# A change to a kernel

A Trainium2 kernel in raw Bass. Each change is traced through the code before it is run; then its result is given, and at the end why.

## The kernel

This version passes the check below. Parts that the changes do not touch are left out, as marked.

~~~python
import concourse.bass as bass
from concourse import mybir
from contextlib import ExitStack
def build(nc, x, src, dst, etype, ew, w0, bias0, gate_w, gate_b, w1, w3, w2, bases, w_comp, bias1, wf, out):
    fp32, bf16, i32, u32 = mybir.dt.float32, mybir.dt.bfloat16, mybir.dt.int32, mybir.dt.uint32
    f32r = mybir.dt.float32r
    ALU = mybir.AluOpType
    ACT = mybir.ActivationFunctionType
    AX = mybir.AxisListType.X
    P = 128
    N, D = x.shape
    T = N // P
    K = D // P
    EDGES = src.shape[0]
    EC = EDGES // P
    E, _, M = w1.shape
    MC = M // P
    R, B = w_comp.shape
    NBIN = wf.shape[0]
    G, TOPG, TOPK, SCALE = 8, 4, 8, 2.5
    GE = E // G
    EPS = 1e-5
    BINS = [-1.5, -1.0, -0.5, 0.0, 0.5, 1.0, 1.5]
    W = 64
    NS = 8
    PR = 4
    HALF = NS // 2
    ROUNDS = E // 2 // PR
    U = K * D
    NP = E // 2
    NOVMAX = 32
    NEG, TAKEN = -1.0e30, -3.0e30
    CELLS = N * N
    ROWS = CELLS + P
    table = nc.dram_tensor("cell_table", [ROWS, B], fp32, kind="Internal").ap()
    ctx = ExitStack()
    with ctx:
        def sb(name, shape, dt=fp32):
            return ctx.enter_context(nc.sbuf_tensor(name, shape, dt))
        def sem(name):
            return ctx.enter_context(nc.semaphore(name))
        ring13 = sb("ring13", [P, NS, U])
        with nc.sbuf_tensor("ring2", [P, NS, M * D // P], fp32) as ring2:
            pass
        wsp = sb("split_units", [P, 2, 2, U], f32r)
        cellw = sb("split_cells", [P, 2, 2, T * N], f32r)
        fr = sb("split_arena", [P, 6144], f32r)
        extra = sb("extra", [P, EDGES])
        areg = sb("areg", [P, EDGES])
        pa = sb("pair_arena", [P, 5121 + 1024])
        xcur = sb("xcur", [P, T, D])
# ... lines 52 to 54 left out
        before = sb("before", [P, P])
# ... lines 56 to 67 left out
        warm = sb("warm", [P, 1])
        src_i = sb("src_i", [P, EC], i32)
        dst_i = sb("dst_i", [P, EC], i32)
        srcf = sb("srcf", [P, EC])
        dstf = sb("dstf", [P, EC])
        key = sb("key", [P, EC])
        ew_sb = sb("ew_sb", [P, EC])
        wc_sb = sb("wc_sb", [R, B])
        wcb = sb("wcomp_thirds", [R, 3, B], bf16)
        coef = sb("coef", [P, EC, B])
        csum = coef
        idx = sb("idx", [P, EC], u32)
        idx_now = sb("idx_now", [P, 1], u32)
        csum_now = sb("csum_now", [P, B])
        waiter = sb("waiter", [P, 1])
        gateb_sb = sb("gateb_sb", [P, E])
        gT = sb("gT", [P, K, E])
        sel = sb("sel", [P, T, E])
        gw = sb("gw", [P, T, E])
        rankm = sb("rankm", [P, T, E])
        gsc = sb("gsc", [P, T, 16])
        v8 = sb("v8", [P, T, 8])
        grep = sb("grep", [P, T, 16])
        gmask = sb("gmask", [P, T, G])
        gpen = sb("gpen", [P, T, G])
        den = sb("den", [P, T])
# ... lines 94 to 112 left out
        NH = EC // 2
# ... lines 114 to 123 left out
        atab = areg[:, 0:T * N * B].rearrange("p (t d b) -> p t d b", t=T, b=B)
        zero = pa[:, 0:ROWS * B // P // 8]
# ... lines 126 to 143 left out
        hb = pa[:, 3073:4609].bitcast(bf16).rearrange("p (i t d) -> p i t d", i=3, t=T)
        h_r = extra[:, 0:T * D].rearrange("p (t d) -> p t d", t=T)
        xw = pa[:, 1792:2048].rearrange("p (k s) -> p k s", k=K)
        hw = pa[:, 2048:2176].rearrange("p (m s) -> p m s", m=MC)
        PTw = pa[:, 2304:2560]
        yw = pa[:, 2560:3072]
        PT = fr[:, 3840:4352].rearrange("p (u t s) -> p u t s", u=2, t=T)
        yy = fr[:, 4352:5376].rearrange("p (h d) -> p h d", h=2)
        zz = fr[:, 0:4096].rearrange("p (u h k n) -> p u h k n", u=2, h=2, k=K)
        mrow = extra[:, 0:NBIN * N].rearrange("p (b n) -> p b n", b=NBIN)
        yb = fr[:, 0:4096].rearrange("p (u h t d) -> p u h t d", u=2, h=2, t=T)
        def cells(part, b):
            return cellw[:, part, b % 2].rearrange("p (t d) -> p t d", t=T)
        hT3 = fr[:, 4096:6144].rearrange("p (h k n) -> p h k n", h=2, k=K)
        ps = ctx.enter_context(nc.psum_tensor("ps", [P, 8, 512], fp32))
        s_x, s_w0, s_edges, s_ew, s_wc, s_rel = (sem(n) for n in (
            "x_loaded", "w0_loaded", "edges_loaded", "ew_loaded", "wcomp_loaded", "relations_loaded"))
        s_gate, s_gateb, s_b0, s_b1 = (sem(n) for n in ("gate_loaded", "gateb_loaded", "bias0_loaded", "bias1_loaded"))
        s_up13 = [sem(f"w13_pair{i}_loaded") for i in range(HALF)]
        s_down2 = [sem(f"w2_pair{i}_loaded") for i in range(HALF)]
        s_mat = [sem(f"matrix{i}_loaded") for i in range(NS)]
        s_zeroset, s_zeroed, s_cellsum, s_scat, s_atab = (sem(n) for n in (
            "zero_set", "table_zeroed", "cell_sums_made", "scattered", "table_loaded"))
        s_const, s_dve, s_pool = sem("constants_made"), sem("dve_chain"), sem("pool_chain")
        s_key, s_onehot, s_keyrow, s_keyrow_sb, s_eq, s_relh = (sem(n) for n in (
            "key_made", "onehots_made", "keyrow_done", "keyrow_copied", "equalities_made", "relation_onehot_made"))
        s_coefps, s_coef, s_csps = sem("coef_product"), sem("coef_made"), sem("cellsum_product")
        s_adj, s_T0, s_T0sb, s_o0, s_h1, s_hT, s_hTsb = (sem(n) for n in (
            "adj_made", "adj_h_product", "adj_h_copied", "gcn_product", "h1_made", "hT_done", "hT_copied"))
        s_gT, s_gTsb, s_logit, s_score, s_sel, s_rank, s_route, s_ovtab = (sem(n) for n in (
            "gateT_done", "gateT_copied", "logits_done", "scores_made", "selected", "ranks_done", "routed", "overflow_listed"))
        s_P, s_xgp, s_xg, s_PTp, s_PT = (sem(n) for n in (
            "onehot_made", "gather_done", "gathered_copied", "PT_and_slot_weight_product", "PT_copied"))
        s_uhi, s_ulo, s_uused, s_up, s_used = (sem(n) for n in (
            "matrix_hi", "matrix_lo", "matrices_used", "up_done", "down_done"))
        s_sg, s_hid, s_T, s_hidT, s_gsp, s_gs = (sem(n) for n in (
            "silu_made", "hidden_made", "hidden_transposed", "hiddenT_copied", "slot_weight_product", "slot_weight"))
        s_yh, s_yl, s_comb, s_h1st, s_rest, s_hb, s_ovd = (sem(n) for n in (
            "y_hi", "y_lo", "combined", "thirds_act", "rests_pool", "h_thirds_made", "overflow_diag"))
        s_wcb = sem("wcomp_thirds_made")
        s_mrow_sb, s_hml, s_h0 = sem("mask_rows_copied"), sem("masked_lo_made"), sem("h0_made")
        s_now = sem("chunk_in_place")
        s_alo_first, s_mrow_first, s_hml_first = (sem(n) for n in (
            "first_cells_lo", "first_mask_rows_in_sbuf", "first_masked_lo"))
        s_ahi, s_alo, s_h2T, s_h2Tsb, s_rel_out, s_bin_out = (sem(n) for n in (
            "cells_hi", "cells_lo", "h2T_done", "h2T_copied", "relational_sum_done", "binned_sum_done"))
        s_ohread, s_y0, s_y0sb, s_lk, s_lkT, s_y0d = (sem(n) for n in (
            "onehots_read", "xw_product", "xw_copied", "links_copied", "links_transposed", "xw_scaled"))
        o_w, o_P, o_xgp, o_xg, o_gs, o_PT, o_up, o_silu, o_hh, o_T, o_Tc, o_down, o_y, o_done = (
            sem("over_" + n) for n in ("loaded", "onehot", "gather", "xg_copied", "slot_weight", "PT_copied", "up",
                                       "silu", "hidden", "transposed", "hiddenT_copied", "down", "y_copied", "done"))
        s_h2, s_cused, s_yzhi, s_yzlo, s_h3, s_h3T, s_h3Tsb = (sem(n) for n in (
# ... lines 196 to 201 left out
        def _(sp):
            sp.dma_start(xcur[:, :, :], x.rearrange("(t p) d -> p t d", p=P)).then_inc(s_x, 16)
            sp.dma_start(w0_sb, w0.rearrange("(p k) o -> p k o", k=K)).then_inc(s_w0, 16)
            def load_13(q, j):
                for i in range(2):
                    one = bass.ds(2 * q + i, 1)
                    slot = 2 * j + i
                    sp.dma_start(ring13[:, slot, 0:U // 2],
                                 w1[one].rearrange("a (p k) m -> p (a k m)", k=K)).then_inc(s_up13[j], 16)
                    sp.dma_start(ring13[:, slot, U // 2:U],
                                 w3[one].rearrange("a (p k) m -> p (a k m)", k=K)).then_inc(s_up13[j], 16)
            def load_2(q, j):
                for i in range(2):
                    sp.dma_start(ring2[:, 2 * j + i, :],
                                 w2[bass.ds(2 * q + i, 1)].rearrange("a (p k) m -> p (a k m)", k=MC)).then_inc(s_down2[j], 16)
            for q in range(HALF):
                load_13(q, q)
                load_2(q, q)
            with sp.Fori(1, ROUNDS) as r:
                for j in range(HALF):
                    sp.wait_ge(s_up, r * HALF - HALF + j + 1)
                    load_13(r * HALF + j, j)
                    sp.wait_ge(s_used, r * HALF - HALF + j + 1)
                    load_2(r * HALF + j, j)
            def load_matrix(b):
                of = bases[b] if b < B else wf[b - B]
                for half in range(2):
                    cols = slice(half * U // 2, (half + 1) * U // 2)
                    sp.dma_start(ring13[:, b % NS, cols],
                                 of.rearrange("(p k) o -> p (k o)", k=K)[:, cols]).then_inc(s_mat[b % NS], 16)
            for b in range(NS):
                sp.wait_ge(s_up, NP - HALF + b // 2 + 1)
                load_matrix(b)
            sp.wait_ge(s_ovtab, 1)
            nov = sp.value_load(ov_i[0:1, NOVMAX:NOVMAX + 1], min_val=0, max_val=NOVMAX - 1)
            with sp.If(nov > 0):
                with sp.Fori(0, nov) as v:
                    one = bass.ds(sp.value_load(ov_i[0:1, bass.ds(v, 1)], min_val=0, max_val=E - 1), 1)
                    sp.wait_ge(o_done, v + 1)
                    sp.dma_start(extra[:, 0:1024], w1[one].rearrange("a (p k) m -> p (a k m)", k=K)).then_inc(o_w, 16)
                    sp.dma_start(extra[:, 1024:2048], w3[one].rearrange("a (p k) m -> p (a k m)", k=K)).then_inc(o_w, 16)
                    sp.dma_start(extra[:, 2048:3072], w2[one].rearrange("a (p k) m -> p (a k m)", k=MC)).then_inc(o_w, 16)
            for b in range(NS, B + NBIN):
                sp.wait_ge(s_ulo, 2 * (b - NS) + 2)
                load_matrix(b)
            for t in range(T):
                sp.wait_ge(s_fin, t + 1)
                sp.dma_start(out[t * P:(t + 1) * P, :], xcur[:, t, :]).then_inc(s_out, 16)
            sp.wait_ge(s_out, 16 * T)
        @block.gpsimd
        def _(pool):
            gp = nc.gpsimd
            chain = [0]
            def link(ins):
                chain[0] += 1
                ins.then_inc(s_pool, 1)
                pool.wait_ge(s_pool, chain[0])
            gp.iota(iota_n[:, :], [[1, N]], base=0, channel_multiplier=0, allow_small_or_imprecise_dtypes=True)
            gp.iota(iota_w[:, :], [[1, W]], base=0, channel_multiplier=0, allow_small_or_imprecise_dtypes=True)
            gp.iota(spare[:, :], [[1, 1]], base=CELLS, channel_multiplier=1, allow_small_or_imprecise_dtypes=True)
            gp.iota(pidx[:, :], [[1, 1]], base=0, channel_multiplier=1, allow_small_or_imprecise_dtypes=True)
            gp.memset(gsc[:, :, :], NEG)
            for i, edge in enumerate(BINS):
                gp.memset(bins[:, i + 1:i + 2], edge)
            link(gp.memset(ones[:, :], 1.0))
            gp.memset(onesb[:, :], 1.0)
            gp.affine_select(out=ident[:, :], in_=ones[:, :], compare_op=ALU.is_equal, fill=0.0, base=0,
                             pattern=[[-1, P]], channel_multiplier=1)
            gp.affine_select(out=before[:, :], in_=ones[:, :], compare_op=ALU.is_gt, fill=0.0, base=0,
                             pattern=[[1, P]], channel_multiplier=-1).then_inc(s_const, 1)
            pool.wait_ge(s_const, 1)
            gp.tensor_copy(identb[:, :], ident[:, :]).then_inc(s_const, 1)
            gp.memset(zero, 0.0).then_inc(s_zeroset, 1)
            pool.wait_ge(s_rel, 16)
            pool.wait_ge(s_const, 1)
            gp.tensor_scalar(relh, rel_i, pidx[0:R, 0:1], None, ALU.is_equal).then_inc(s_relh, 1)
            pool.wait_ge(s_ohread, EC)
            pool.wait_ge(s_h1, 1)
            pool.wait_ge(s_h1st, 1)
            gp.tensor_tensor(h_r, h[:, :, :], hb[:, 0], ALU.subtract).then_inc(s_rest, 1)
            pool.wait_ge(s_h1st, 2)
            gp.tensor_tensor(h_r, h_r, hb[:, 1], ALU.subtract).then_inc(s_rest, 1)
            pool.wait_ge(s_hb, 1)
            for c in range(EC):
                if c % 4 == 0:
                    pool.wait_ge(s_keyrow_sb, c // 4 + 1)
                last = gp.tensor_scalar(eq[:, c, :], keyrow[:, c, :], key[:, c:c + 1], None, ALU.is_equal)
            link(last)
            gp.tensor_tensor(eqb, eq, before[:, :].unsqueeze(1).to_broadcast([P, EC, P]),
                             ALU.mult).then_inc(s_eq, 1)
            pool.wait_ge(s_zeroed, 128)
            pool.wait_ge(s_cellsum, 1)
            link(gp.tensor_scalar(isdup[:, :], dup[:, :], 0.0, None, ALU.is_gt))
            link(gp.tensor_scalar(idxf[:, :], key[:, :], spare[:, 0:1], None, ALU.subtract))
            link(gp.tensor_tensor(idxf[:, :], idxf[:, :], isdup[:, :], ALU.mult))
            link(gp.tensor_tensor(idxf[:, :], key[:, :], idxf[:, :], ALU.subtract))
            link(gp.tensor_copy(idx[:, :], idxf[:, :]))
            def scatter(c, one):
                if not (isinstance(c, int) and c == 0):
                    pool.wait_ge(s_scat, 16 * c)
                gp.tensor_copy(idx_now[:, :], idx[:, one])
                gp.tensor_copy(csum_now[:, :], csum[:, one, :].rearrange("p c b -> p (c b)")).then_inc(s_now, 1)
                pool.wait_ge(s_now, c + 1)
                gp.tensor_tensor(waiter[:, :], spare[:, :], spare[:, :], ALU.add)
                gp.indirect_dma_start(out=table, out_offset=bass.IndirectOffsetOnAxis(ap=idx_now[:, :], axis=0),
                                      in_=csum_now[:, :], in_offset=None, compute_op=ALU.add).then_inc(s_scat, 16)
            scatter(0, slice(0, 1))
            with pool.Fori(1, EC) as c:
                scatter(c, bass.ds(c, 1))
            pool.wait_ge(s_scat, 16 * EC)
            pool.dma_start(areg[:, 0:T * N * B].rearrange("p (t r) -> p t r", t=T),
                           table[0:CELLS, :].rearrange("(t p d) b -> p t (d b)", t=T, p=P)).then_inc(s_atab, 16)
            pool.wait_ge(s_ahi, 1)
            pool.wait_ge(s_atab, 16)
            gp.tensor_tensor(cells(1, 0), atab[:, :, :, 0], cells(0, 0).bitcast(fp32), ALU.subtract).then_inc(s_alo_first, 1)
            pool.wait_ge(s_h3Tsb, 2)
            pool.wait_ge(s_mrow_first, 1)
            for b in range(1, NBIN):
                if b >= 2:
                    pool.wait_ge(s_mrow_sb, b // 2)
                if b >= 2:
                    pool.wait_ge(s_uused, B + b - 1)
                gp.tensor_tensor(zz[:, b % 2, 1], hT3[:, 1].bitcast(fp32),
                                 mrow[:, b, :].unsqueeze(1).to_broadcast([P, K, N]), ALU.mult).then_inc(s_hml, 1)
        @block.scalar
        def _(act):
            sc = nc.scalar
            ints = "(p c) -> p c"
# ... lines 330 to 336 left out
            act.dma_start(bias0_sb, bias0.rearrange("(a e) -> a e", a=1).broadcast_to([P, D])).then_inc(s_b0, 16)
            act.dma_start(bias1_sb[:, :], bias1.rearrange("(a e) -> a e", a=1).broadcast_to([P, D])).then_inc(s_b1, 16)
            act.wait_ge(s_const, 1)
            sc.activation(den[:, 0:1], ones[:, 0:1], ACT.Sigmoid)
            act.wait_ge(s_T0, 1)
            sc.copy(hT[:, :, :], ps[:, 6:8, :].rearrange("p a (k n) -> p (a k) n", k=2)).then_inc(s_T0sb, 1)
            act.wait_ge(s_gT, 1)
            sc.copy(gT[:, :, :], ps[:, 4, 0:K * E].rearrange("p (k e) -> p k e", k=K)).then_inc(s_gTsb, 1)
            for t in range(T):
                act.wait_ge(s_y0, t + 1)
                sc.copy(y0[:, t, :], ps[:, t, :]).then_inc(s_y0sb, 1)
            act.wait_ge(s_zeroset, 1)
            tz = table.rearrange("(p r) b -> p (r b)", p=P)
            q = ROWS * B // P // 8
            for i in range(8):
                act.dma_start(tz[:, i * q:(i + 1) * q], zero).then_inc(s_zeroed, 16)
            for g in range((EC + 3) // 4):
                n = min(4, EC - 4 * g)
                act.wait_ge(s_keyrow, g + 1)
                sc.copy(areg[:, g * 512:g * 512 + n * P], ps[:, g % 2, 0:n * P]).then_inc(s_keyrow_sb, 1)
            act.wait_ge(s_h1, 1)
            sc.copy(hb[:, 0], h[:, :, :]).then_inc(s_h1st, 1)
            act.wait_ge(s_hT, 1)
            sc.copy(hT[:, 0:2, :], ps[:, 2, :].rearrange("p (k n) -> p k n", k=2)).then_inc(s_hTsb, 1)
            act.wait_ge(s_logit, 1)
            sc.activation(scores[:, :, :], ps[:, 4, 0:T * E].rearrange("p (t e) -> p t e", t=T),
                          ACT.Sigmoid).then_inc(s_score, 1)
            act.wait_ge(s_rest, 1)
# ... lines 365 to 367 left out
            def gathered(p, u):
                act.wait_ge(s_xgp, p + 1)
                sc.copy(xg[:, u], ps[:, 0, :].rearrange("p (k s) -> p k s", k=K)).then_inc(s_xg, 1)
            def y_hi(p):
                act.wait_ge(s_used, p + 1)
                sc.copy(yy[:, 0, :], ps[:, 4, :]).then_inc(s_yh, 1)
            def pair(p, u, first=False, last=False):
                act.wait_ge(s_up, p + 1)
                sc.activation(sg, ps[:, 2 + u, 0:M], ACT.Silu).then_inc(s_sg, 1)
                if not first:
                    y_hi(p - 1)
                if not last:
                    gathered(p + 1, 1 - u)
                act.wait_ge(s_T, p + 1)
                sc.copy(hidT, ps[:, 1, 0:MC * P].rearrange("p (m s) -> p m s", m=MC)).then_inc(s_hidT, 1)
            def cells_hi(b):
                if b >= 2:
                    act.wait_ge(s_cused, b - 1)
                sc.copy(cells(0, b), atab[:, :, :, b]).then_inc(s_ahi, 1)
            gathered(0, 0)
            sc.activation(warm[:, :], ones[:, 0:1], ACT.Silu)
            for j in range(PR):
                pair(j, j % 2, first=j == 0)
            with act.Fori(1, ROUNDS - 1) as r:
                for j in range(PR):
                    pair(r * PR + j, j % 2)
            for j in range(PR):
                pair((ROUNDS - 1) * PR + j, j % 2, last=j == PR - 1)
            def matrix_hi(b):
                act.wait_ge(s_mat[b % NS], 32 * (b // NS + 1))
                if b < 2:
                    act.wait_ge(s_used, NP - 2 + 2 * b)
                else:
                    act.wait_ge(s_uused, b - 1)
                for half in range(2):
                    c = slice(half * U // 2, (half + 1) * U // 2)
                    sc.copy(wsp[:, b % 2, 0, c], ring13[:, b % NS, c]).then_inc(s_uhi, 1)
            matrix_hi(0)
            y_hi(NP - 1)
# ... lines 407 to 409 left out
            act.wait_ge(s_comb, NP)
            with act.If(nov > 0):
                with act.Fori(0, nov) as v:
                    act.wait_ge(o_xgp, v + 1)
                    sc.copy(xw, ps[:, 0, 0:K * W].rearrange("p (k s) -> p k s", k=K)).then_inc(o_xg, 1)
# ... lines 415 to 419 left out
            def split_next(b):
                if b + 2 < B + NBIN:
                    matrix_hi(b + 2)
            act.wait_ge(s_h2T, 1)
            sc.copy(hT3[:, 0], ps[:, 6:8, :].rearrange("p a (k n) -> p (a k) n", k=2)).then_inc(s_h2Tsb, 1)
            def based_hi(b):
                act.wait_ge(s_uused, b + 1)
                if b >= 2:
                    act.wait_ge(s_cused, b - 1)
                sc.copy(yb[:, b % 2, 0], ps[:, 2 * (b % 2):2 * (b % 2) + 2, :]).then_inc(s_yzhi, 1)
            for b in range(B):
                based_hi(b)
                split_next(b)
                if b == 1:
                    act.wait_ge(s_atab, 16)
                    cells_hi(0)
                    cells_hi(1)
                if 1 <= b < B - 1:
                    cells_hi(b + 1)
            act.wait_ge(s_h3T, 1)
            sc.copy(hT3[:, 0], ps[:, 4:6, :].rearrange("p a (k n) -> p (a k) n", k=2)).then_inc(s_h3Tsb, 1)
            for g in range(1, NBIN // 2):
                act.wait_ge(s_mrow, 2 * g + 2)
                sc.copy(mrow[:, 2 * g:2 * g + 2, :], ps[:, g, :].rearrange("p (b n) -> p b n", b=2)).then_inc(s_mrow_sb, 1)
            for b in range(B, B + NBIN):
                split_next(b)
        @block.vector
        def _(dve):
            v_ = nc.vector
            chain = [0]
            def link(ins):
                chain[0] += 1
                ins.then_inc(s_dve, 1)
                dve.wait_ge(s_dve, chain[0])
            def matrix_lo(b):
                for half in range(2):
                    c = slice(half * U // 2, (half + 1) * U // 2)
                    dve.wait_ge(s_uhi, 2 * b + half + 1)
                    v_.tensor_tensor(wsp[:, b % 2, 1, c], ring13[:, b % NS, c], wsp[:, b % 2, 0, c].bitcast(fp32),
                                     ALU.subtract).then_inc(s_ulo, 1)
            def rsqrt(out_, in_, add):
                link(v_.tensor_scalar(nw_v[:, :], in_, add, None, ALU.add))
                link(v_.tensor_scalar(nw_i[:, :], nw_v[:, :].bitcast(i32), 1, None, ALU.logical_shift_right))
                link(v_.tensor_scalar(out_.bitcast(i32), nw_i[:, :], -1.0, float(0x5F3759DF), ALU.mult, ALU.add))
                for _ in range(3):
                    link(v_.scalar_tensor_tensor(out=nw_t[:, :], in0=out_, scalar=-0.5, in1=nw_v[:, :],
                                                 op0=ALU.mult, op1=ALU.mult))
                    link(v_.tensor_tensor(nw_t[:, :], nw_t[:, :], out_, ALU.mult))
                    link(v_.scalar_tensor_tensor(out=out_, in0=nw_t[:, :], scalar=1.5, in1=out_,
                                                 op0=ALU.add, op1=ALU.mult))
            def norm_stats(begun=False):
                if not begun:
                    for t in range(T):
                        link(v_.bn_stats(stats[:, t, :], xcur[:, t, :]))
                for t in range(T):
                    link(v_.bn_aggr(mv[:, t, :], stats[:, t, :]))
                rsqrt(rstd[:, :], mv[:, :, 1], EPS)
# ... lines 477 to 485 left out
            v_.scalar_tensor_tensor(out=key[:, :], in0=srcf[:, :], scalar=float(N), in1=dstf[:, :],
                                    op0=ALU.mult, op1=ALU.add).then_inc(s_key, 1)
            dve.wait_ge(s_const, 1)
            def onehots(c, one, j, first=False):
                if not first:
                    dve.wait_ge(s_ohread, c - NH + 1)
                v_.tensor_scalar(S1[:, j, :], iota_n[:, :], srcf[:, one], None, ALU.is_equal)
                v_.tensor_scalar(D1[:, j, :], iota_n[:, :], dstf[:, one], None, ALU.is_equal).then_inc(s_onehot, 1)
            for j in range(NH):
                onehots(j, slice(j, j + 1), j, first=True)
# ... lines 496 to 520 left out
            for t in range(T):
                v_.tensor_scalar(y0[:, t, :], y0[:, t, :], dinv[:, t:t + 1], None, ALU.mult).then_inc(s_y0d, 1)
            for t in range(T):
                dve.wait_ge(s_o0, t + 1)
# ... lines 525 to 550 left out
            for t in range(T):
                link(v_.match_replace(out=grep[:, t, :], in_to_replace=v8[:, t, :], in_values=gsc[:, t, :],
                                      imm_value=TAKEN))
            link(v_.tensor_scalar(gmask[:, :, :], grep[:, :, 0:G], 2 * NEG, None, ALU.is_lt))
            link(v_.tensor_scalar(gpen[:, :, :], gmask[:, :, :], 1.0, -NEG, ALU.subtract, ALU.mult))
            sv = s[:, :, :].rearrange("p t (g e) -> p (t g) e", g=G)
            gmv = gmask[:, :, :].rearrange("p t g -> p (t g)").unsqueeze(2).to_broadcast([P, T * G, GE])
            gpv = gpen[:, :, :].rearrange("p t g -> p (t g)").unsqueeze(2).to_broadcast([P, T * G, GE])
            link(v_.tensor_tensor(sv, sv, gmv, ALU.mult))
            link(v_.tensor_tensor(sv, sv, gpv, ALU.add))
            for t in range(T):
                link(v_.max(v8[:, t, :], s[:, t, :]))
                link(v_.match_replace(out=rep[:, t, :], in_to_replace=v8[:, t, :], in_values=s[:, t, :],
                                      imm_value=TAKEN))
            v_.tensor_scalar(sel[:, :, :], rep[:, :, :], 2 * NEG, None, ALU.is_lt).then_inc(s_sel, 1)
            dve.wait_ge(s_sel, 1)
            link(v_.tensor_tensor(gw[:, :, :], scores[:, :, :], sel[:, :, :], ALU.mult))
            link(v_.tensor_reduce(den[:, :], gw[:, :, :], AX, ALU.add))
            link(v_.reciprocal(den[:, :], den[:, :]))
            for t in range(T):
                link(v_.tensor_scalar(gw[:, t, :], gw[:, t, :], den[:, t:t + 1], SCALE, ALU.mult, ALU.mult))
            dve.wait_ge(s_rank, 1)
            link(v_.scalar_tensor_tensor(out=rankm[:, :, :], in0=ps[:, 5, 0:T * E].rearrange("p (t e) -> p t e", t=T),
                                         scalar=1.0, in1=sel[:, :, :], op0=ALU.add, op1=ALU.mult))
            link(v_.tensor_scalar(rankm[:, :, :], rankm[:, :, :], -1.0, None, ALU.add))
            iota_b = iota_w[:, :].unsqueeze(1).to_broadcast([P, 2, W])
            def make_onehots(p, u):
                for t in range(T):
                    ranks = rankm[:, t, bass.ds(2 * p, 2)].unsqueeze(2).to_broadcast([P, 2, W])
                    last = v_.tensor_tensor(Pb[:, u, t].rearrange("p (i s) -> p i s", i=2), iota_b, ranks, ALU.is_equal)
                last.then_inc(s_P, 1)
            dve.wait_ge(s_zeroed, 128)
            make_onehots(0, 0)
            make_onehots(1, 1)
            link(v_.tensor_copy(gwb[:, :, :, 0], gw[:, :, :]))
            link(v_.tensor_tensor(gw_r[:, :, :], gw[:, :, :], gwb[:, :, :, 0], ALU.subtract))
            link(v_.tensor_copy(gwb[:, :, :, 1], gw_r[:, :, :]))
            link(v_.tensor_tensor(gw_r[:, :, :], gw_r[:, :, :], gwb[:, :, :, 1], ALU.subtract))
            v_.tensor_copy(gwb[:, :, :, 2], gw_r[:, :, :]).then_inc(s_route, 1)
            v_.tensor_copy(cnt[:, :], ps[:, 5, T * E:T * E + E]).then_inc(s_sel, 1)
            GS = T * P
            def slot_weights(p):
                for i in range(2):
                    rows = slice(i * W, (i + 1) * W)
                    last = v_.tensor_reduce(gs[rows, :], ps[rows, 5, GS + 3 * i:GS + 3 * i + 3], AX, ALU.add)
                last.then_inc(s_gs, 1)
            def y_lo(p):
                dve.wait_ge(s_yh, p + 1)
                v_.tensor_tensor(yy[:, 1, :], ps[:, 4, :], yy[:, 0, :].bitcast(fp32), ALU.subtract).then_inc(s_yl, 1)
            def edge_sums_out():
                dve.wait_ge(s_csps, 1)
                v_.tensor_copy(dup[:, :], ps[:, 5, EC * B:EC * (B + 1)])
                v_.tensor_copy(csum[:, :, :], ps[:, 5, 0:EC * B].rearrange("p (c b) -> p c b", b=B)).then_inc(s_cellsum, 1)
                o = EC * (B + 1)
                v_.tensor_copy(ov_i[:, 0:NOVMAX], ps[:, 5, o:o + NOVMAX])
                v_.tensor_copy(ov_k[:, :], ps[:, 5, o + NOVMAX:o + 2 * NOVMAX]).then_inc(o_done, 1)
                v_.tensor_copy(ov_i[:, NOVMAX:NOVMAX + 1], oincl[:, E - 1:E]).then_inc(s_ovtab, 1)
            def pair(p, u, first=False, last=False, edges=False, ahead=True):
                dve.wait_ge(s_gs, p + 1)
                dve.wait_ge(s_sg, p + 1)
                v_.scalar_tensor_tensor(out=hid, in0=ps[:, 2 + u, M:2 * M], scalar=gs[:, 0:1], in1=sg,
                                        op0=ALU.mult, op1=ALU.mult).then_inc(s_hid, 1)
                if edges:
                    edge_sums_out()
                if not first:
                    y_lo(p - 1)
                dve.wait_ge(s_PTp, p + 1)
                if not last:
                    slot_weights(p + 1)
                v_.tensor_copy(PT[:, u], ps[:, 5, 0:T * P].rearrange("p (t s) -> p t s", t=T)).then_inc(s_PT, 1)
                if ahead:
                    make_onehots(p + 2, u)
            def list_windows():
# ... lines 624 to 636 left out
                v_.tensor_scalar(ov_d[:, 0:NOVMAX], ident[:, 0:NOVMAX], ov_e[:, 0:1], None, ALU.mult)
                v_.tensor_scalar(ov_d[:, NOVMAX:], ident[:, 0:NOVMAX], ov_m[:, 0:1], None, ALU.mult).then_inc(s_ovd, 1)
                dve.wait_ge(s_coef, 1)
                link(v_.tensor_copy(coef3[:, :, 0, :], coef[:, :, :]))
# ... lines 641 to 652 left out
            for j in range(PR):
                pair((ROUNDS - 1) * PR + j, j % 2, last=j == PR - 1, ahead=j < PR - 2)
            def cells_lo(b):
                dve.wait_ge(s_ahi, b + 1)
                v_.tensor_tensor(cells(1, b), atab[:, :, :, b], cells(0, b).bitcast(fp32), ALU.subtract).then_inc(s_alo, 1)
            matrix_lo(0)
            y_lo(NP - 1)
# ... lines 660 to 663 left out
            with dve.If(nov > 0):
                with dve.Fori(0, nov) as v:
# ... lines 666 to 671 left out
                    dve.wait_ge(o_xgp, v + 1)
                    v_.tensor_reduce(gs[0:W, :], ps[0:W, 1, MC * P:MC * P + 3], AX, ALU.add).then_inc(o_gs, 1)
                    dve.wait_ge(o_gs, v + 1)
                    dve.wait_ge(o_silu, v + 1)
# ... lines 676 to 681 left out
            for t in range(T):
                link(v_.tensor_tensor(xcur[:, t, :], xcur[:, t, :], ps[:, 6 + t, :], ALU.add))
            norm_stats()
            for t in range(T):
                v_.tensor_scalar(h[:, t, :], xcur[:, t, :], mv[:, t, 0:1], rstd[:, t:t + 1],
                                 ALU.subtract, ALU.mult).then_inc(s_h2, 1)
            dve.wait_ge(s_h2Tsb, 1)
            v_.tensor_tensor(hT3[:, 1], ps[:, 6:8, :].rearrange("p a (k n) -> p (a k) n", k=2),
                             hT3[:, 0].bitcast(fp32), ALU.subtract).then_inc(s_h2Tsb, 1)
            dve.wait_ge(s_b1, 16)
            for t in range(T):
                link(v_.tensor_tensor(xcur[:, t, :], xcur[:, t, :], bias1_sb[:, :], ALU.add))
            link(v_.memset(above[:, :, 0:1], 1.0))
            link(v_.memset(above[:, :, NBIN:NBIN + 1], 0.0))
            def split_next(b):
                if b + 2 < B + NBIN:
                    matrix_lo(b + 2)
            def based_lo(b):
                dve.wait_ge(s_yzhi, b + 1)
                v_.tensor_tensor(yb[:, b % 2, 1], ps[:, 2 * (b % 2):2 * (b % 2) + 2, :],
                                 yb[:, b % 2, 0].bitcast(fp32), ALU.subtract).then_inc(s_yzlo, 1)
            for b in range(B):
                based_lo(b)
                if b + 1 < B:
                    split_next(b)
                if b == 1:
                    cells_lo(1)
                if 1 <= b < B - 1:
                    cells_lo(b + 1)
            for t in range(T):
                dve.wait_ge(s_rel_out, t + 1)
                link(v_.tensor_tensor(xcur[:, t, :], xcur[:, t, :], ps[:, 4 + t, :], ALU.add))
                link(v_.bn_stats(stats[:, t, :], xcur[:, t, :]))
            norm_stats(begun=True)
            for t in range(T):
                v_.tensor_scalar(h[:, t, :], xcur[:, t, :], mv[:, t, 0:1], rstd[:, t:t + 1],
                                 ALU.subtract, ALU.mult).then_inc(s_h3, 1)
            dve.wait_ge(s_h3, T)
            for t in range(T):
                link(v_.tensor_scalar(above[:, t, 1:NBIN], bins[:, 1:NBIN], h[:, t, 0:1], None, ALU.is_lt))
            v_.tensor_tensor(binm[:, :, :], above[:, :, 0:NBIN], above[:, :, 1:NBIN + 1], ALU.subtract).then_inc(s_mb, 1)
            dve.wait_ge(s_mrow, 2)
            v_.tensor_copy(mrow[:, 0:2, :], ps[:, 0, :].rearrange("p (b n) -> p b n", b=2)).then_inc(s_mrow_first, 1)
            def masked(b, part, done):
                if b >= 2:
                    dve.wait_ge(s_mrow_sb, b // 2)
                    dve.wait_ge(s_uused, B + b - 1)
                v_.tensor_tensor(zz[:, b % 2, part], hT3[:, part].bitcast(fp32),
                                 mrow[:, b, :].unsqueeze(1).to_broadcast([P, K, N]), ALU.mult).then_inc(done, 1)
# ... lines 731 to 733 left out
            v_.tensor_tensor(hT3[:, 1], ps[:, 4:6, :].rearrange("p a (k n) -> p (a k) n", k=2),
                             hT3[:, 0].bitcast(fp32), ALU.subtract).then_inc(s_h3Tsb, 1)
            dve.wait_ge(s_h3Tsb, 2)
            masked(0, 1, s_hml_first)
# ... lines 738 to 742 left out
            for t in range(T):
                dve.wait_ge(s_bin_out, t + 1)
                v_.tensor_tensor(xcur[:, t, :], xcur[:, t, :], ps[:, 6 + t, :], ALU.add).then_inc(s_fin, 1)
        @block.tensor
        def _(pe):
            mm = nc.tensor.matmul
            tr = nc.tensor.transpose
            def transpose_h(bank, done, ready=None):
                for t in range(T):
                    if ready is not None:
                        pe.wait_ge(ready, t + 1)
                    for k in range(K):
                        o = (k % 2) * N + t * P
                        last = tr(ps[:, bank + k // 2, o:o + P], h[:, t, k::K], ident[:, :])
                last.then_inc(done, 1)
# ... lines 758 to 760 left out
            def count(c):
                pe.wait_ge(s_onehot, c + 1)
                for t in range(T):
                    last = mm(ps[:, 2 + t, 0:N], S1[:, c % NH, t * P:(t + 1) * P], D1[:, c % NH, :],
                              start=c == 0, stop=c == EC - 1)
                last.then_inc(s_ohread, 1)
# ... lines 767 to 792 left out
            def key_rows(g):
                if g >= 2:
                    pe.wait_ge(s_keyrow_sb, g - 1)
                for c in range(4 * g, min(4 * g + 4, EC)):
                    last = mm(ps[:, g % 2, (c % 4) * P:(c % 4 + 1) * P], key[:, c:c + 1].to_broadcast([P, P]),
                              ident[:, :], start=True, stop=True)
                last.then_inc(s_keyrow, 1)
# ... lines 800 to 820 left out
            def keep_clock_up(n):
                for _ in range(n):
                    mm(ps[:, 0, :], identb[:, :], hb[:, 0, 0, :], start=True, stop=True)
# ... lines 824 to 833 left out
            def split_product(out_, pairs, n, start=True, stop=True):
                for k in range(n):
                    (xh, xl), (wh, wl) = pairs(k)
                    mm(out_, xh, wh, start=start and k == 0, stop=False, skip_group_check=True)
                    mm(out_, xh, wl, start=False, stop=False, skip_group_check=True)
                    last = mm(out_, xl, wh, start=False, stop=stop and k == n - 1, skip_group_check=True)
                return last
            def gather(p, u):
                pe.wait_ge(s_P, p + 1)
                for k in range(K):
                    for i in range(3):
                        for t in range(T):
                            last = mm(ps[:, 0, k * P:(k + 1) * P], hb[:, i, t, k::K], Pb[:, u, t, :],
                                      start=i == 0 and t == 0, stop=i == 2 and t == T - 1)
                last.then_inc(s_xgp, 1)
            def weights(p, u):
                for t in range(T):
                    last = mm(ps[:, 5, T * P:T * P + 6], Pb[:, u, t, :],
                              gwb[:, t, bass.ds(2 * p, 2), :].rearrange("p e i -> p (e i)"),
                              start=t == 0, stop=t == T - 1)
                return last
            def up(p, j, u, done):
                pe.wait_ge(s_xg, p + 1)
                pe.wait_ge(s_up13[j], 64 * done)
                w13 = ring13[:, 2 * j:2 * j + 2, :].rearrange("p i (a k m) -> p i a k m", a=2, k=K)
                for k in range(K):
                    for i in range(2):
                        rows = slice(i * W, (i + 1) * W)
                        last = mm(ps[rows, 2 + u, :], xg[:, u, k, rows], w13[:, i, :, k, :], start=k == 0, stop=k == K - 1)
                last.then_inc(s_up, 1)
            def down(p, j, done):
                pe.wait_ge(s_hidT, p + 1)
                pe.wait_ge(s_down2[j], 32 * done)
                for m in range(MC):
                    for i in range(2):
                        rows = slice(i * W, (i + 1) * W)
                        last = mm(ps[rows, 4, :], hidT[:, m, rows], ring2[:, 2 * j + i, m * D:(m + 1) * D],
                                  start=m == 0, stop=m == MC - 1)
                last.then_inc(s_used, 1)
            def combine(p, u, start):
                pe.wait_ge(s_yl, p + 1)
                pe.wait_ge(s_PT, p + 1)
                for t in range(T):
                    for h_ in range(2):
                        last = mm(ps[:, 6 + t, :], PT[:, u, t, :], yy[:, h_, :], start=start and h_ == 0, stop=True,
                                  skip_group_check=True)
                last.then_inc(s_comb, 1)
            def edge_sums():
                pe.wait_ge(s_eq, 1)
                pe.wait_ge(s_ovd, 2)
                pe.wait_ge(s_PT, PR - 1)
                pe.wait_ge(s_gs, PR)
                for c in range(EC):
                    for i in range(3):
                        last = mm(ps[:, 5, c * B:(c + 1) * B], eq[:, c, :], coef3[:, c, i, :], start=i == 0, stop=i == 2)
                for c in range(EC):
                    last = mm(ps[:, 5, EC * B + c:EC * B + c + 1], eqb[:, c, :], onesb[:, :], start=True, stop=True)
                o = EC * (B + 1)
                mm(ps[:, 5, o:o + 2 * NOVMAX], ones[:, :], ov_d[:, :], start=True, stop=True).then_inc(s_csps, 1)
            def pair(p, j, done, first=False, second=False, last=False, edges=False):
                u = j % 2
                up(p, j, u, done)
                if not first:
                    down(p - 1, (j - 1) % HALF, done if j > 0 else done - 1)
                if edges:
                    edge_sums()
                if not last:
                    gather(p + 1, 1 - u)
                pe.wait_ge(s_gs, p + 1)
                if not first:
                    pe.wait_ge(s_PT, p)
                if edges:
                    pe.wait_ge(s_cellsum, 1)
                    pe.wait_ge(o_done, 1)
                if not last:
                    weights(p + 1, 1 - u)
                pe.wait_ge(s_hid, p + 1)
                for m in range(MC):
                    last_t = tr(ps[:, 1, m * P:(m + 1) * P], hid[:, m::MC], ident[:, :])
                last_t.then_inc(s_T, 1)
                for t in range(T):
                    last_t = mm(ps[:, 5, t * P:(t + 1) * P], Pb[:, u, t, :], identb[:, :], start=True, stop=True)
                last_t.then_inc(s_PTp, 1)
                if not first:
                    combine(p - 1, 1 - u, second)
# ... lines 919 to 970 left out
            def unit_parts(e, k):
                return [wsp[:, e % 2, part, k * D:(k + 1) * D] for part in range(2)]
            keep_clock_up(20)
            def based_place(b, t):
                return ps[:, 2 * (b % 2) + t, :]
            def first_base_product():
                pe.wait_ge(s_ulo, 2)
                pe.wait_ge(s_h2Tsb, 1)
                for t in range(T):
                    for k in range(K):
                        for part in range(2):
                            mm(based_place(0, t), hT3[:, 0, k, t * P:(t + 1) * P], unit_parts(0, k)[part],
                               start=k == 0 and part == 0, stop=False, skip_group_check=True)
                pe.wait_ge(s_h2Tsb, 2)
                for t in range(T):
                    for k in range(K):
                        last = mm(based_place(0, t), hT3[:, 1, k, t * P:(t + 1) * P], unit_parts(0, k)[0],
                                  start=False, stop=k == K - 1, skip_group_check=True)
                last.then_inc(s_uused, 1)
            def base_product(b):
                pe.wait_ge(s_ulo, 2 * b + 2)
                if b >= 2:
                    pe.wait_ge(s_yzlo, b - 1)
                for t in range(T):
                    last = split_product(based_place(b, t),
                                         lambda k: ([hT3[:, h_, k, t * P:(t + 1) * P] for h_ in range(2)], unit_parts(b, k)), K)
                last.then_inc(s_uused, 1)
            def links_product(b):
                pe.wait_ge(s_yzlo, b + 1)
                if b == 0:
                    pe.wait_ge(s_alo_first, 1)
                else:
                    pe.wait_ge(s_alo, b)
                for dt in range(T):
                    last = split_product(ps[:, 4 + dt, :],
                                         lambda st: ([cells(h_, b)[:, st, dt * P:(dt + 1) * P] for h_ in range(2)],
                                                     [yb[:, b % 2, h_, st, :] for h_ in range(2)]),
                                         T, start=b == 0, stop=b == B - 1)
                    if b == B - 1:
                        last.then_inc(s_rel_out, 1)
                if b < B - 1:
                    last.then_inc(s_cused, 1)
            transpose_h(6, s_h2T, ready=s_h2)
            first_base_product()
            for b in range(B):
# ... lines 1016 to 1028 left out
            for t in range(T):
                for k in range(K):
                    for i, w in enumerate(unit_parts(0, k)):
                        mm(ps[:, 6 + t, :], zz[:, 0, 0, k, t * P:(t + 1) * P], w, start=k == 0 and i == 0, stop=False,
                           skip_group_check=True)
# ... lines 1034 to 1051 left out
_INS = ["x", "src", "dst", "edge_type_32", "edge_weight1", "L0_gnn_weight", "L0_gnn_bias", "L0_ffn_gate_w",
        "L0_ffn_gate_b", "L0_ffn_w1", "L0_ffn_w3", "L0_ffn_w2", "L1_gnn_bases", "L1_gnn_w_comp",
        "L1_gnn_h_bias", "L1_ffn_W"]
def kernel(**inputs):
# ... lines 1056 to 1061 left out
    for name in _INS:
        a = _np.ascontiguousarray(inputs[name])
        arrays[f"in_{name}_dram"] = a
        args.append(nc.dram_tensor(f"in_{name}_dram", a.shape, _mybir.dt.from_np(a.dtype), kind="ExternalInput").ap())
    n, d = arrays["in_x_dram"].shape
    res = nc.dram_tensor("out_0_dram", (n, d), _mybir.dt.float32, kind="ExternalOutput").ap()
# ... lines 1068 to 1071 left out
~~~

## The check

Each version is built for the chip and then run in the instruction-level simulator with its race detector on. The run must end, and the outputs must be finite and agree with the reference within bounds. A version can fail by a data race, a semaphore race, a deadlock, NaN or inf, wrong values, a read of memory that it has not written, or a refusal by the build. The simulator fills memory that was never written with NaN and refuses most reads of bytes that still belong to an earlier tile.

## Change 1, to the kernel above

~~~diff
--- before.py
+++ after.py
@@ -32,7 +32,7 @@
     NEG, TAKEN = -1.0e30, -3.0e30
     CELLS = N * N
     ROWS = CELLS + P
-    table = nc.dram_tensor("cell_table", [ROWS, B], fp32, kind="Internal").ap()
+    tables = [nc.dram_tensor(f"cell_table{i}", [ROWS, B], fp32, kind="Internal").ap() for i in range(2)]
     ctx = ExitStack()
     with ctx:
         def sb(name, shape, dt=fp32):
@@ -77,8 +77,8 @@
         coef = sb("coef", [P, EC, B])
         csum = coef
         idx = sb("idx", [P, EC], u32)
-        idx_now = sb("idx_now", [P, 1], u32)
-        csum_now = sb("csum_now", [P, B])
+        idx_now = sb("idx_now", [P, 2], u32)
+        csum_now = sb("csum_now", [P, 2, B])
         waiter = sb("waiter", [P, 1])
         gateb_sb = sb("gateb_sb", [P, E])
         gT = sb("gT", [P, K, E])
@@ -162,8 +162,9 @@
         s_up13 = [sem(f"w13_pair{i}_loaded") for i in range(HALF)]
         s_down2 = [sem(f"w2_pair{i}_loaded") for i in range(HALF)]
         s_mat = [sem(f"matrix{i}_loaded") for i in range(NS)]
-        s_zeroset, s_zeroed, s_cellsum, s_scat, s_atab = (sem(n) for n in (
-            "zero_set", "table_zeroed", "cell_sums_made", "scattered", "table_loaded"))
+        s_zeroset, s_zeroed, s_cellsum, s_atab, s_tabsum = (sem(n) for n in (
+            "zero_set", "tables_zeroed", "cell_sums_made", "tables_loaded", "tables_added"))
+        s_scat = [sem("scattered_even"), sem("scattered_odd")]
         s_const, s_dve, s_pool = sem("constants_made"), sem("dve_chain"), sem("pool_chain")
         s_key, s_onehot, s_keyrow, s_keyrow_sb, s_eq, s_relh = (sem(n) for n in (
             "key_made", "onehots_made", "keyrow_done", "keyrow_copied", "equalities_made", "relation_onehot_made"))
@@ -232,6 +233,7 @@
             for b in range(NS):
                 sp.wait_ge(s_up, NP - HALF + b // 2 + 1)
                 load_matrix(b)
+            sp.wait_ge(s_tabsum, 1)
             sp.wait_ge(s_ovtab, 1)
             nov = sp.value_load(ov_i[0:1, NOVMAX:NOVMAX + 1], min_val=0, max_val=NOVMAX - 1)
             with sp.If(nov > 0):
@@ -289,31 +291,38 @@
             link(last)
             gp.tensor_tensor(eqb, eq, before[:, :].unsqueeze(1).to_broadcast([P, EC, P]),
                              ALU.mult).then_inc(s_eq, 1)
-            pool.wait_ge(s_zeroed, 128)
+            pool.wait_ge(s_zeroed, 256)
             pool.wait_ge(s_cellsum, 1)
             link(gp.tensor_scalar(isdup[:, :], dup[:, :], 0.0, None, ALU.is_gt))
             link(gp.tensor_scalar(idxf[:, :], key[:, :], spare[:, 0:1], None, ALU.subtract))
             link(gp.tensor_tensor(idxf[:, :], idxf[:, :], isdup[:, :], ALU.mult))
             link(gp.tensor_tensor(idxf[:, :], key[:, :], idxf[:, :], ALU.subtract))
             link(gp.tensor_copy(idx[:, :], idxf[:, :]))
-            def scatter(c, one):
-                if not (isinstance(c, int) and c == 0):
-                    pool.wait_ge(s_scat, 16 * c)
-                gp.tensor_copy(idx_now[:, :], idx[:, one])
-                gp.tensor_copy(csum_now[:, :], csum[:, one, :].rearrange("p c b -> p (c b)")).then_inc(s_now, 1)
+            def scatter(i, c, one, odd):
+                if not (isinstance(i, int) and i == 0):
+                    pool.wait_ge(s_scat[odd], 16 * i)
+                gp.tensor_copy(idx_now[:, odd:odd + 1], idx[:, one])
+                gp.tensor_copy(csum_now[:, odd], csum[:, one, :].rearrange("p c b -> p (c b)")).then_inc(s_now, 1)
                 pool.wait_ge(s_now, c + 1)
                 gp.tensor_tensor(waiter[:, :], spare[:, :], spare[:, :], ALU.add)
-                gp.indirect_dma_start(out=table, out_offset=bass.IndirectOffsetOnAxis(ap=idx_now[:, :], axis=0),
-                                      in_=csum_now[:, :], in_offset=None, compute_op=ALU.add).then_inc(s_scat, 16)
-            scatter(0, slice(0, 1))
-            with pool.Fori(1, EC) as c:
-                scatter(c, bass.ds(c, 1))
-            pool.wait_ge(s_scat, 16 * EC)
-            pool.dma_start(areg[:, 0:T * N * B].rearrange("p (t r) -> p t r", t=T),
-                           table[0:CELLS, :].rearrange("(t p d) b -> p t (d b)", t=T, p=P)).then_inc(s_atab, 16)
+                gp.indirect_dma_start(out=tables[odd], out_offset=bass.IndirectOffsetOnAxis(ap=idx_now[:, odd:odd + 1], axis=0),
+                                      in_=csum_now[:, odd], in_offset=None, compute_op=ALU.add).then_inc(s_scat[odd], 16)
+            for odd in range(2):
+                scatter(0, odd, slice(odd, odd + 1), odd)
+            with pool.Fori(1, EC // 2) as i:
+                for odd in range(2):
+                    scatter(i, 2 * i + odd, bass.ds(2 * i + odd, 1), odd)
+            for odd, to in enumerate((areg, extra)):
+                pool.wait_ge(s_scat[odd], 16 * (EC // 2))
+                pool.dma_start(to[:, 0:T * N * B].rearrange("p (t r) -> p t r", t=T),
+                               tables[odd][0:CELLS, :].rearrange("(t p d) b -> p t (d b)", t=T, p=P)).then_inc(s_atab, 16)
+            pool.wait_ge(s_atab, 32)
+            gp.tensor_tensor(areg[:, 0:T * N * B], areg[:, 0:T * N * B], extra[:, 0:T * N * B], ALU.add).then_inc(s_tabsum, 1)
             pool.wait_ge(s_ahi, 1)
-            pool.wait_ge(s_atab, 16)
+            pool.wait_ge(s_tabsum, 1)
             gp.tensor_tensor(cells(1, 0), atab[:, :, :, 0], cells(0, 0).bitcast(fp32), ALU.subtract).then_inc(s_alo_first, 1)
+            pool.wait_ge(s_ahi, 2)
+            gp.tensor_tensor(cells(1, 1), atab[:, :, :, 1], cells(0, 1).bitcast(fp32), ALU.subtract).then_inc(s_alo_first, 1)
             pool.wait_ge(s_h3Tsb, 2)
             pool.wait_ge(s_mrow_first, 1)
             for b in range(1, NBIN):
@@ -346,10 +355,11 @@
                 act.wait_ge(s_y0, t + 1)
                 sc.copy(y0[:, t, :], ps[:, t, :]).then_inc(s_y0sb, 1)
             act.wait_ge(s_zeroset, 1)
-            tz = table.rearrange("(p r) b -> p (r b)", p=P)
             q = ROWS * B // P // 8
-            for i in range(8):
-                act.dma_start(tz[:, i * q:(i + 1) * q], zero).then_inc(s_zeroed, 16)
+            for table in tables:
+                tz = table.rearrange("(p r) b -> p (r b)", p=P)
+                for i in range(8):
+                    act.dma_start(tz[:, i * q:(i + 1) * q], zero).then_inc(s_zeroed, 16)
             for g in range((EC + 3) // 4):
                 n = min(4, EC - 4 * g)
                 act.wait_ge(s_keyrow, g + 1)
@@ -391,6 +401,9 @@
             with act.Fori(1, ROUNDS - 1) as r:
                 for j in range(PR):
                     pair(r * PR + j, j % 2)
+            act.wait_ge(s_tabsum, 1)
+            cells_hi(0)
+            cells_hi(1)
             for j in range(PR):
                 pair((ROUNDS - 1) * PR + j, j % 2, last=j == PR - 1)
             def matrix_hi(b):
@@ -430,10 +443,6 @@
             for b in range(B):
                 based_hi(b)
                 split_next(b)
-                if b == 1:
-                    act.wait_ge(s_atab, 16)
-                    cells_hi(0)
-                    cells_hi(1)
                 if 1 <= b < B - 1:
                     cells_hi(b + 1)
             act.wait_ge(s_h3T, 1)
@@ -579,7 +588,7 @@
                     ranks = rankm[:, t, bass.ds(2 * p, 2)].unsqueeze(2).to_broadcast([P, 2, W])
                     last = v_.tensor_tensor(Pb[:, u, t].rearrange("p (i s) -> p i s", i=2), iota_b, ranks, ALU.is_equal)
                 last.then_inc(s_P, 1)
-            dve.wait_ge(s_zeroed, 128)
+            dve.wait_ge(s_zeroed, 256)
             make_onehots(0, 0)
             make_onehots(1, 1)
             link(v_.tensor_copy(gwb[:, :, :, 0], gw[:, :, :]))
@@ -704,8 +713,6 @@
                 based_lo(b)
                 if b + 1 < B:
                     split_next(b)
-                if b == 1:
-                    cells_lo(1)
                 if 1 <= b < B - 1:
                     cells_lo(b + 1)
             for t in range(T):
@@ -997,10 +1004,10 @@
                 last.then_inc(s_uused, 1)
             def links_product(b):
                 pe.wait_ge(s_yzlo, b + 1)
-                if b == 0:
-                    pe.wait_ge(s_alo_first, 1)
+                if b < 2:
+                    pe.wait_ge(s_alo_first, b + 1)
                 else:
-                    pe.wait_ge(s_alo, b)
+                    pe.wait_ge(s_alo, b - 1)
                 for dt in range(T):
                     last = split_product(ps[:, 4 + dt, :],
                                          lambda st: ([cells(h_, b)[:, st, dt * P:(dt + 1) * P] for h_ in range(2)],
~~~

### Trace

1. Hunks in order.
 - DRAM: `table` becomes `tables[0..1]`, each [ROWS, B].
 - SBUF: `idx_now` becomes [P, 2] and `csum_now` becomes [P, 2, B].
 - Semaphores: `s_tabsum` is new, and `s_scat` becomes a list of two.
 - SP: a wait on `s_tabsum` precedes the overflow loads into `extra`.
 - Pool: `s_zeroed` target 256, scatters alternate by parity, two loads go to `areg` and `extra`, an add into `areg`, and a new low part for cell 1.
 - ACT: 16 zeroing DMAs; `cells_hi(0)` and `cells_hi(1)` move before the last FFN round.
 - DVE: `s_zeroed` target 256; `cells_lo(1)` removed.
 - PE: `links_product` waits on `s_alo_first` at b+1 for b < 2, otherwise on `s_alo` at b-1.

2. Sizes from the printed code. `xg` fills one bank as K*P = 512, so K = 4 and D = 512. Overflow loads of 1024 columns per matrix give M = 256. Four k-blocks of N in two banks give N = 256 and T = 2. `extra[:, 2048:3072]` needs EDGES of at least 3072. The exact EDGES and B come from the inputs, which are not printed. With EDGES = 4096, EC is 32, NH is 16, and `T*N*B` = 512*B fits for B up to 8. The parity loop needs an even EC. The existing `NH = EC // 2` with slot `c % NH` suits that but does not prove it; 4096 is a natural size.

3. Zeroing. ACT issues 2*8 DMAs of 16, a total of 256. Both waiters use 256, the full sum, so no partial count is trusted, which matches the Trainium skill's DMA page on shared semaphores. The source `zero` in `pa` now stays read for longer. Could a writer hit it early? DVE waits for 256 before `make_onehots(0, 0)`. Pool writes `eqb` before its own wait, as in the version before, where nothing printed between `s_zeroset` and `eqb` waited for the zeroing. Its address is in left-out lines, and a doubled read time adds no new unordered pair, since that pair was already unordered. Each table is also fully covered: 8 pieces of q columns each.

4. Scatter by hand. For i=0, odd=0, there is no scat wait; column 0 is written, `s_now` reaches 1 and the wait is c+1 = 1. For i=0, odd=1, column 1 is written and the wait is 2. For i=1, odd=0, the wait is `s_scat[0]` >= 16, so scatter 0 has landed before column 0 is rewritten; c = 2 and the `s_now` wait is 3. For i=8, odd=1, the wait is `s_scat[1]` >= 128, exactly eight odd scatters, and c = 17. With EDGES = 4096, the last trip is i=15, odd=1: the wait is 240 and c = 31. Only one scatter per semaphore is ever in flight, so no increment of a later DMA can stand in for an earlier one.

5. Are two accumulating DMAs in flight safe? The Trainium skill's DMA page warns that an accumulate loses writes made to the same bytes in between. Even chunks go to `tables[0]` and odd chunks to `tables[1]`, so the bytes differ, and chunks of one parity are serialised by step 4. Within a chunk, `isdup` sends repeated keys to `spare`, rows CELLS+p, one per partition. `idx` = key - (key - spare)*isdup is unique per DMA, as before.

6. Are the operands legal? `idx_now[:, odd:odd+1]` is [P, 1] u32 at an element-aligned address. `csum_now[:, odd]` is [P, B] with contiguous rows and the partition in dim 0. The `idx_now` copy carries no increment of its own, but it precedes the counted copy and the `waiter` instruction with the same partitions per Q7 core. The Pool page describes core k working on its own 16 partitions in instruction order. The DMA descriptor side reads across cores, and only the second copy is counted; each core finishes its first copy before its second, so the full completion covers both.

7. Table loads. `wait_ge(s_scat[odd], 16 * (EC // 2))` is 256 for each parity with EDGES = 4096 and precedes the read of that table. The first load may overlap odd scatters, but those touch the other table. Both loads increment `s_atab`; the only wait is 32, the full total. The add then reads both regions and writes `areg` in place over identical patterns. Both inputs are SBUF.

8. Who else holds `extra`? `h_r` lives there, and Pool passes `s_hb` after the thirds are made. The definition of `eq` is left out. If it lies in `extra`, its Pool read precedes `s_eq`, its PE reads end before `s_csps`, and DVE waits for that before `s_cellsum`, on which Pool waited. The overflow loads come after the new `sp.wait_ge(s_tabsum, 1)`. `mrow` is written by DVE only after `cells_lo(2)` waited for `s_ahi` >= 3, and ACT made that after its own `s_tabsum` wait. ACT writes of `mrow` follow by program order. `areg` was last read as `keyrow` before `link(last)`.

9. Can ACT's early wait for `s_tabsum` deadlock? Pool needs `s_zeroed` (ACT, long before), `s_keyrow_sb` (also before the FFN) and `s_cellsum`. The last comes from the `edges` pair. `edge_sums` waits for `s_PT` >= 3 and `s_gs` >= 4, which pairs 0 to 2 and the slot weights made before them supply, so it belongs to p = 3. The exact call is in left-out lines. ACT supplies pairs through `(ROUNDS - 1) * PR - 1` before stopping. Pool's scatter needs nothing from the last round. SP's wait for `s_tabsum` stands after its FFN loads, so it starves nobody. No cycle appears.

10. `cellw` is now written during the FFN. Does it overlay something live? `ring2` is 8*1024*4 = 32768 bytes per partition and was released. `wsp` is 2*2*2048*4 = 32768 bytes, which covers it exactly when the allocator reuses the space. `matrix_hi` agrees: it waits for NP-2 for half 0 and NP for half 1. `cellw` comes after that, so no ring bytes fall under it. Whether a left-out alias uses `cellw` in the FFN cannot be read; the printed FFN views `PT`, `yy`, `xw`, `hw` and `hb` are in `fr` and `pa`.

11. Low parts and counts. Pool waits for `s_ahi` >= 1, makes cell 0, waits for 2, makes cell 1, and `s_alo_first` reaches 2. PE waits for 1 at b=0 and 2 at b=1. DVE's first `s_alo` is `cells_lo(2)`, and PE at b=2 waits for 1. At b = B-1 PE waits for B-2, and DVE makes cells 2 to B-1, which is B-2 increments.

12. Slot reuse. `cells_hi(2)` waits for `s_cused` >= 1, after PE finished with slot 0; DVE's low write waits for `s_ahi` >= 3. Slot 1 at b=3 needs `s_cused` >= 2, and PE waited for `s_alo_first` >= 2 before that product, so Pool's write is ordered before DVE's. Removing `cells_lo(1)` takes away only its `s_ahi` >= 2 wait. `cells_lo(2)` waits for a higher count. ACT's order of `based_hi(1)` then `cells_hi(2)` makes no new demand on PE.

13. Space grows by 4 + 4*B bytes, and two semaphores are added. Neither total can be formed from the page, but the growth is small.

14. Weighing: no fault survives. The riskiest new access is the DMA into `extra` beside the PE reads of the edge matrices, closed by `pool.wait_ge(s_cellsum, 1)`, with `sp.wait_ge(s_tabsum, 1)` guarding the other side. Residual risk lies in left-out aliases of `cellw` and `extra`. The forecast is a pass.

Verdict before the run: it passes the check (chance of passing: 82 in 100).

### Result

The version passed the check.

## Why change 1 passed

A near version failed with a semaphore race:

~~~text
SemaphoreRace: PE (I-3072) waits for semaphore $192 cells_lo >= 1, which can be met by Pool (I-441) (incremented it to 1) and also by DVE (I-1464) (incremented it to 2): on hardware the wait may pass after either.
~~~

From that version to this one:

~~~diff
--- before.py
+++ after.py
@@ -323,5 +323,5 @@
             gp.tensor_tensor(cells(1, 0), atab[:, :, :, 0], cells(0, 0).bitcast(fp32), ALU.subtract).then_inc(s_alo_first, 1)
             pool.wait_ge(s_ahi, 2)
-            gp.tensor_tensor(cells(1, 1), atab[:, :, :, 1], cells(0, 1).bitcast(fp32), ALU.subtract).then_inc(s_alo, 1)
+            gp.tensor_tensor(cells(1, 1), atab[:, :, :, 1], cells(0, 1).bitcast(fp32), ALU.subtract).then_inc(s_alo_first, 1)
             pool.wait_ge(s_h3Tsb, 2)
             pool.wait_ge(s_mrow_first, 1)
@@ -1005,8 +1005,8 @@
             def links_product(b):
                 pe.wait_ge(s_yzlo, b + 1)
-                if b == 0:
-                    pe.wait_ge(s_alo_first, 1)
+                if b < 2:
+                    pe.wait_ge(s_alo_first, b + 1)
                 else:
-                    pe.wait_ge(s_alo, b)
+                    pe.wait_ge(s_alo, b - 1)
                 for dt in range(T):
                     last = split_product(ps[:, 4 + dt, :],
~~~

The easiest place to break is the low part of cell 1, whose writer moves from DVE to Pool while DVE still makes cells 2 onward. In the near version Pool's cell-1 subtraction ended in `.then_inc(s_alo, 1)`, and DVE's `cells_lo(2)` incremented `s_alo` too. PE's wait at b = 1 was `pe.wait_ge(s_alo, b)`, that is 1. DVE's only wait there, `s_ahi` >= 3, follows ACT's copies and PE's first `s_cused`, not Pool's cell 1. Either increment could therefore come first, which is the message's pair: Pool (I-441) and DVE (I-1464). Had DVE been first, PE could have read `cells(1, 1)` before Pool wrote it (not run).

The passing version gives each engine its own semaphore. Pool alone raises `s_alo_first`, to 1 and then 2, and PE waits `pe.wait_ge(s_alo_first, b + 1)` for b < 2. DVE alone raises `s_alo`, which reaches b-1 after cell b, matching `pe.wait_ge(s_alo, b - 1)`. The deciding rule comes from the message: a wait must not be satisfiable by either of two engines' increments when the one it did not count is ordered neither after the wait nor after the one it counted. The producers and counts come from the code.

On a chip. No chip run of this version is shown, and a pass in the simulator leaves that open.

The trace in hindsight. The forecast was right. Step 11 decided it: Pool takes `s_alo_first` to 2, and DVE makes B-2 increments of `s_alo`, so every PE wait on these two has one producer. The step counted this correctly but did not state the two-producer hazard, and step 14 named the load into `extra` as riskiest instead. Steps 3, 8, 9 and 10 leaned on left-out definitions or calls, and step 2 assumed EDGES = 4096. The pass settles, for the simulator only, the doubts about aliases of `cellw` and `extra` and about the `edges` pair.

To carry over. When one item of a counted series moves to another engine, list every incrementer of the semaphore and check, where the old and new engines both raise it, that each increment a wait does not count is ordered after that wait or after the increments it counts. Then recount the waits on both semaphores for the first moved item, the first item that stayed, and the last.
